# A change to a kernel

A Trainium2 kernel in Tile. Each change is traced through the code before it is run; then its result is given, and at the end why.

## The inputs

From the reference program:

~~~python
kernel_name = 'mk_xattn_seq_d2_seqx_r2_b4c051'
~~~

The reference program's inputs, by name, type and shape:

~~~text
x: float32 [4, 1024, 512]
ctx_1024: float32 [4, 64, 512]
L0_xattn_Wq_s: float32 [16, 512, 32]
L0_xattn_bq_s: float32 [16, 32]
L0_xattn_Wk_s: float32 [16, 512, 32]
L0_xattn_bk_s: float32 [16, 32]
L0_xattn_Wv_s: float32 [16, 512, 32]
L0_xattn_bv_s: float32 [16, 32]
L0_xattn_W1: float32 [512, 512]
L0_xattn_b1: float32 [512]
L0_xattn_g1: float32 [512]
L0_xattn_be1: float32 [512]
L0_xattn_Wq_c: float32 [16, 512, 32]
L0_xattn_bq_c: float32 [16, 32]
L0_xattn_Wk_c: float32 [16, 512, 32]
L0_xattn_bk_c: float32 [16, 32]
L0_xattn_Wv_c: float32 [16, 512, 32]
L0_xattn_bv_c: float32 [16, 32]
L0_xattn_W2: float32 [512, 512]
L0_xattn_b2: float32 [512]
L0_xattn_g2: float32 [512]
L0_xattn_be2: float32 [512]
L0_xattn_g3: float32 [512]
L0_xattn_be3: float32 [512]
L0_xattn_Wf1: float32 [512, 2048]
L0_xattn_bf1: float32 [2048]
L0_xattn_Wf2: float32 [2048, 512]
L0_xattn_bf2: float32 [512]
L1_xattn_Wt: float32 [512, 512]
L1_xattn_bt: float32 [512]
L1_xattn_Wv: float32 [512, 512]
L1_xattn_bv: float32 [512]
L1_xattn_Wg: float32 [512, 1024]
L1_xattn_bg: float32 [512]
L1_xattn_gamma: float32 [512]
L1_xattn_beta: float32 [512]
~~~

## The kernel

This version passes the check below. Parts that the changes do not touch are left out, as marked.

~~~python
import math
from contextlib import ExitStack
import concourse.bass as bass
import concourse.tile as tile
from concourse import mybir
from concourse._compat import with_exitstack
from concourse.masks import make_identity
F32 = mybir.dt.float32
FR = mybir.dt.float32r
AF = mybir.ActivationFunctionType
ALU = mybir.AluOpType
AX = mybir.AxisListType
PSUM = bass.MemoryType.PSUM
DRAM = bass.MemoryType.DRAM
P = 128
B, T, C, H = 4, 1024, 512, 16
DH = C // H
S = 64
FF = 4 * C
NC = C // P
NF = FF // P
TG = 512
NJ = TG // P
NG = T // TG
NT = T // P
HG = P // DH
EPS = 1e-5
QSCALE = math.sqrt(DH)
# ... lines 29 to 34 stand in the diff
ROWS = ["b1", "b2", "bv_c", "bf2", "gamma", "beta", "bg", "bv1"]
def raw(ap):
    return ap.bitcast(F32)
@with_exitstack
def decoder_then_fusion(ctx: ExitStack, tc: tile.TileContext, x, ctxT, cols, rows,
                        Wq_s, Wk_s, Wv_s, W1, Wq_c, Wk_c, Wv_c, W2, Wf1, Wf2,
                        Wt, WvT, WgT, out):
    nc = tc.nc
    const = ctx.enter_context(tc.tile_pool(name="const", reuse_waits="tile", bufs=1))
    small = ctx.enter_context(tc.tile_pool(name="small", reuse_waits="tile", bufs=8))
    dram = ctx.enter_context(tc.tile_pool(name="dram", bufs=1, space=DRAM))
    def chunks(w):
        return w.rearrange("(c p) n -> p c n", p=P)
    def load_row(pool, name, eng=None):
        i = ROWS.index(name)
        t = pool.tile([P, C], F32, tag=f"row_{name}", name=f"row_{name}")
        (eng or nc.scalar).dma_start(t, rows[i : i + 1, :].to_broadcast([P, C]))
        return t
    def split(hi, lo, src, uid, lo_eng=None):
        nc.scalar.copy(hi, src)
        (lo_eng or nc.vector).tensor_tensor(lo, src, hi, ALU.subtract)
    def split_biased(hi, lo, src, bias):
        nc.scalar.activation(hi, src, AF.Identity, bias=bias)
        nc.vector.scalar_tensor_tensor(lo, src, bias, hi, ALU.add, ALU.subtract)
    def load_split(pool, stage, w, name, sign=1.0, eng=None, tag="stage", width=C):
        k, n = w.shape[0] // P, w.shape[1]
        hi = pool.tile([P, k, n], FR, tag=f"{name}_hi", name=f"{name}_hi")
        lo = pool.tile([P, k, n], FR, tag=f"{name}_lo", name=f"{name}_lo")
        for c in range(k):
            for m in range(0, n, C):
                st = stage.tile([P, width], F32, tag=tag, name=f"st_{name}_{c}_{m}")[:, :C]
                (eng or nc.sync).dma_start(st, chunks(w)[:, c, m : m + C])
                at = slice(m, m + C)
                nc.scalar.activation(hi[:, c, at], st, AF.Copy, scale=sign)
                if sign == 1.0:
                    nc.vector.tensor_tensor(lo[:, c, at], st, hi[:, c, at], ALU.subtract)
                else:
                    nc.vector.scalar_tensor_tensor(lo[:, c, at], st, sign, hi[:, c, at],
                                                   ALU.mult, ALU.subtract)
        return hi, lo
    def products(ps, a, b, n_terms, a_at, b_at, extra=None):
        last = n_terms - 1
        for c in range(n_terms):
            for k, (i, j) in enumerate(((0, 0), (0, 1), (1, 0))):
                nc.tensor.matmul(ps, a_at(a[i], c), b_at(b[j], c), start=c == 0 and k == 0,
                                 stop=extra is None and c == last and k == 2)
        if extra is not None:
            nc.tensor.matmul(ps, extra[0], extra[1], start=False, stop=True)
    def product_steps(psum_of, a, b, a_at, b_at, width, end):
        held = {}
        def step(c):
            if c == 0:
                held["ps"] = psum_of()
            for k, (i, j) in enumerate(((0, 0), (0, 1), (1, 0))):
                nc.tensor.matmul(held["ps"], a_at(a()[i], c), b_at(b()[j], c),
# ... lines 90 to 96 stand in the diff
        streams = [s for s in streams if s]
        left = [sum(t for t, _ in s) or 1 for s in streams]
        total, at = list(left), [0] * len(streams)
        while any(i < len(s) for i, s in zip(at, streams)):
            k = min((k for k in range(len(streams)) if at[k] < len(streams[k])),
                    key=lambda k: (1 - left[k] / total[k]) / speed[k])
            t, f = streams[k][at[k]]
            if sooner[k]:
                with tc.high_priority(offset=sooner[k]):
                    f()
            else:
                f()
            left[k] -= t
            at[k] += 1
    ident = const.tile([P, P], F32, tag="ident", name="ident")
    make_identity(nc, ident)
    ident_r = const.tile([P, P], FR, tag="ident_r", name="ident_r")
# ... lines 114 to 119 left out
    for i, name in enumerate(("bq_s", "bq_c")):
        nc.vector.tensor_scalar(nbq[:, i * NC : (i + 1) * NC],
                                colv[:, COL_AT[name] : COL_AT[name] + NC], -1.0, None, ALU.mult)
    def col(name, c):
        at = COL_AT[name] + c
        return colv[:, at : at + 1]
    def moments(src, uid):
        stats = small.tile([P, nc.vector.BN_STATS_DIM], F32, tag="stats", name=f"stats_{uid}")
        nc.vector.bn_stats(stats, src)
# ... lines 129 to 134 left out
    def normalise(dst, src, uid):
        mean, rstd = moments(src, uid)
        nc.vector.tensor_scalar(dst, src, mean, rstd, ALU.subtract, ALU.mult)
    def normalised_T(parts, tiles, g, be, uid, new_psum):
        for c in range(NC):
            tp = new_psum(f"tpn_{uid}_{c}")
            for j, t in enumerate(tiles):
                nc.tensor.transpose(tp[:, j * P : (j + 1) * P], t[:, c * P : (c + 1) * P], ident)
            nc.scalar.activation(tp, tp, AF.Identity, bias=col(be, c), scale=col(g, c))
            split(parts[0][:, c, :], parts[1][:, c, :], tp, f"{uid}_{c}")
    groups = [(b, n) for b in range(B) for n in range(NG)]
    def dram_tiles(name, keys, shape):
        return {k: dram.tile(shape, F32, tag=f"{name}_{'_'.join(map(str, k))}",
                             name=f"{name}_{'_'.join(map(str, k))}") for k in keys}
    q_dram, k_dram = (dram_tiles(f"{w}d", [(b, n, g) for b, n in groups for g in range(NC)],
                                 [2 * DH, HG * TG]) for w in "qk")
    v_dram = dram_tiles("vd", [(b,) for b in range(B)], [P, NT, C])
    av_dram = dram_tiles("avd", [(b, n, g) for b, n in groups for g in range(NC)], [P, TG])
    den_dram = dram_tiles("dend", groups, [H, TG])
    inv_dram = dram_tiles("invd", groups, [H, TG])
    tiles_all = [(b, i) for b in range(B) for i in range(NT)]
# ... lines 156 to 158 left out
    side_dram = dram.tile([3, B, C], F32, tag="side_d", name="side_d")
    gate_bias_dram = dram.tile([1, C], F32, tag="gb_d", name="gb_d")
    agree0_dram = dram.tile([1, B], F32, tag="a0_d", name="a0_d")
    kc_dram = dram.tile([P, NC * B * S], F32, tag="kc_d", name="kc_d")
    vc_dram = dram.tile([B * S, C], F32, tag="vc_d", name="vc_d")
    def setup(psum, rows_pool, stage_pool):
# ... lines 165 to 170 left out
        def halve(pool, name, tag=None):
            parts = [pool.tile([P, NC, C], FR, tag=f"{tag or name}{k}", name=f"{name}{k}") for k in range(2)]
            for c in range(NC):
                split(parts[0][:, c], parts[1][:, c], held[name][:, c], f"{name}_{c}")
            held[name] = parts
        def halve_small(name, src):
            shape = [P, NC, src.shape[-1]]
            parts = [rows_pool.tile(shape, FR, tag=f"{name}{k}", name=f"{name}{k}") for k in range(2)]
            nc.vector.tensor_copy(parts[0], src)
            nc.vector.tensor_tensor(parts[1], src, parts[0], ALU.subtract)
            held[name] = parts
        def put(ps, m, bias, dst, uid):
# ... lines 183 to 187 left out
            nc.sync.dma_start(dst, out_row[:m])
        def across(a, m, w, bias, dst, uid):
            return product_steps(lambda: psum(f"psp_{uid}")[:m], lambda: held[a], lambda: held[w],
                                 lambda t, c: t[:, c, :], lambda t, c: t[:, c, :], C,
                                 lambda ps: put(ps, m, bias, dst, uid))
        def across_raw(a, m, w, bias, dst, uid):
            def step(c):
                if c == 0:
                    held["ps"] = psum(f"psp_{uid}")[:m]
                nc.tensor.matmul(held["ps"], held[a][:, c, :], held[w][:, c, :], start=c == 0, stop=c == NC - 1)
                if c == NC - 1:
                    put(held["ps"], m, bias, dst, uid)
            return [(4 * C, lambda c=c: step(c)) for c in range(NC)]
        def matrix(pool):
            def loads():
                load("wt", Wt)
                load("wgt", WgT[:C])
                row("bg")
                row("bv1")
                row("bv_c")
                bt = rows_pool.tile([P, NC, 1], F32, tag="bt", name="bt")
                nc.vector.tensor_copy(bt.rearrange("p c n -> p (c n)"), colv[:, COL_AT["bt"] : COL_AT["bt"] + NC])
                halve_small("bt", bt)
# ... lines 211 to 215 left out
            def merged(ps, o):
                parts = [rows_pool.tile([P, C], FR, tag=f"wm{k}", name=f"wm{k}_{o}") for k in range(2)]
                split(parts[0], parts[1], ps, f"wm_{o}")
                for k in range(2):
                    nc.sync.dma_start(wm_dram[:, k, o], raw(parts[k]))
            steps = [(0, loads), (0, split_loads)]
            for o in range(NC):
                steps += product_steps(lambda o=o: psum(f"pm_{o}"), lambda: held["wt"], lambda: held["wgt"],
                                       lambda w, c, o=o: w[:, c, o * P : (o + 1) * P],
                                       lambda w, c: w[:, c, :], C, lambda ps, o=o: merged(ps, o))
            return steps + across("bt", 1, "wgt", "bg", gate_bias_dram, "b")
        def context(pool):
            def load_context():
                held["kcT"] = pool.tile([P, NC, B * S], F32, tag="kcT", name="kcT_a")
                held["ct"] = [pool.tile([P, NC, B * S], FR, tag=f"ct{k}", name=f"ct{k}") for k in range(2)]
                held["pooled"] = rows_pool.tile([P, NC, B], F32, tag="pooled", name="pooled")
                for c in range(NC):
                    st = rows_pool.tile([P, C], F32, tag="side", name=f"st_ct_{c}", bufs=2)[:, : B * S]
                    nc.scalar.dma_start(st, ctxT[c * P : (c + 1) * P, :])
                    split(held["ct"][0][:, c], held["ct"][1][:, c], st, f"ct_{c}")
                    nc.vector.tensor_reduce(held["pooled"][:, c], st.rearrange("p (b s) -> p b s", s=S),
                                            AX.X, ALU.add)
                nc.vector.tensor_scalar(held["pooled"], held["pooled"], 1.0 / S, None, ALU.mult)
            def weight(name, w):
                parts = [pool.tile([P, NC, C], FR, tag=f"w{k}", name=f"{name}{k}") for k in range(2)]
                for c in range(NC):
                    st = rows_pool.tile([P, C], F32, tag="side", name=f"st_{name}_{c}", bufs=2)
                    nc.scalar.dma_start(st, chunks(w)[:, c])
                    split(parts[0][:, c], parts[1][:, c], st, f"{name}_{c}")
                held[name] = parts
            def keys(ps, g):
# ... lines 247 to 249 left out
            steps = [(0, load_context), (0, lambda: weight("wkc", Wk_c))]
            for g in range(NC):
                steps += product_steps(
                    lambda g=g: psum(f"pkc_{g}")[:, : B * S], lambda: held["wkc"], lambda: held["ct"],
                    lambda w, c, g=g: w[:, c, g * P : (g + 1) * P], lambda t, c: t[:, c, :], B * S,
                    lambda ps, g=g: keys(ps, g))
            steps.append((0, lambda: weight("wvc", Wv_c)))
            for i in range(B * S // P):
                steps += product_steps(
# ... lines 259 to 261 left out
            return steps
        def vision():
            def project():
                ps = psum("pvp")
                for o in range(NC):
                    for c in range(NC):
                        nc.tensor.matmul(ps[:, o * B : (o + 1) * B], held["wvT"][:, c, o * P : (o + 1) * P],
                                         held["pooled"][:, c, :], start=c == 0, stop=c == NC - 1)
                vpT = rows_pool.tile([P, NC, B], F32, tag="vpT", name="vpT")
                for o in range(NC):
                    nc.vector.tensor_scalar(vpT[:, o, :], ps[:, o * B : (o + 1) * B], col("bv1", o), None,
                                            ALU.add)
                held["vpT"] = vpT
            def constant():
                ps = psum("pag0")
                for c in range(NC):
                    nc.tensor.matmul(ps[:1, :B], col("bt", c), held["vpT"][:, c, :], start=c == 0,
                                     stop=c == NC - 1)
                agree0 = rows_pool.tile([1, B], F32, tag="agree0", name="agree0")
                nc.vector.tensor_copy(agree0, ps[:1, :B])
                nc.sync.dma_start(agree0_dram, agree0)
            steps = [(16, project)] + across_raw("pooled", B, "wvT", "bv1", side_dram[0], "v")
            steps.append((0, lambda: load("wt", Wt)))
            steps += across_raw("vpT", B, "wgv", None, side_dram[1], "g") + [(16, constant)]
            return steps + across_raw("vpT", B, "wt", None, side_dram[2], "a")
        return matrix, context, vision
    def self_attention(ph):
        QST, KST = 3, 4
        STACK_ORDER = ["qs2", "ks0", "ks1", "qs0", "qs1", "ks2", "ks3"]
        stacks = {}
        for w in STACK_ORDER:
            stk = ph.enter_context(tc.tile_pool(name=f"stk_{w}", reuse_waits="tile", bufs=1))
# ... lines 294 to 304 stand in the diff
        xp = fronts_of.enter_context(tc.tile_pool(name="xp_a", reuse_waits="tile", bufs=4))
# ... lines 306 to 312 stand in the diff
                                fill=MASKED, base=0, pattern=[[-1, P]], channel_multiplier=1)
        reach = cst.tile([P, P], F32, tag="reach", name="reach")
        nc.gpsimd.memset(reach, -FAR)
        nc.gpsimd.affine_select(out=reach, in_=reach, compare_op=ALU.is_ge, fill=FAR, base=0,
                                pattern=[[1, P]], channel_multiplier=-1)
        ones = cst.tile([P, DH], F32, tag="ones", name="ones")
        nc.gpsimd.memset(ones, 1.0)
        KS, KM = 3 * DH, 3 * DH + 2
        q_stacks = [stacks[f"qs{i}"] for i in range(QST)]
        k_stacks = [stacks[f"ks{i}"] for i in range(KST)]
# ... lines 323 to 330 stand in the diff
            hs = []
            def load(j):
                i = n * NJ + j
                t = xp.tile([P, C], F32, tag="x", name=f"x_{b}_{i}")
                nc.sync.dma_start(t, x[b, i * P : (i + 1) * P, :])
                normalise(t, t, f"{uid}_{j}")
                hs.append(t)
            def turn():
                parts = [xnp.tile([P, NC, TG], FR, tag=f"xn{n}_{k}", name=f"xn{k}_{uid}") for k in range(2)]
# ... lines 340 to 345 stand in the diff
            t = wp.tile([P, 2, NC, w], FR, tag=f"w{w}", name=f"w{which}_{i}", bufs=None if w == P else 1)
            if (which, i) in slices:
                nc.sync.dma_start(raw(t), slices[which, i])
                return t
            src, sign = sources[which]
            st = ptp.tile([P, 2, TG], F32, tag="pT", name=f"st_{which}_{i}")
            st = st.rearrange("p a b -> p (a b)")[:, : NC * w].rearrange("p (c n) -> p c n", c=NC)
            nc.sync.dma_start(st, chunks(src)[:, :, i * w : (i + 1) * w])
            nc.scalar.activation(t[:, 0], st, AF.Copy, scale=sign)
            nc.vector.scalar_tensor_tensor(t[:, 1], st, sign, t[:, 0], ALU.mult, ALU.subtract)
            slices[which, i] = dram.tile([P, 2, NC, w], F32, tag=f"w{which}{i}", name=f"w{which}{i}")
            nc.sync.dma_start(slices[which, i], raw(t))
            return t
        ws = {}
        def values(b, n, half):
            def load():
                if n == 0:
                    ws["v"] = weight_slice("v", half, C // 2)
            def end(ps, j):
                v = outp.tile([P, C // 2], F32, tag="vout", name=f"vout_{b}_{n}_{half}_{j}")
                nc.scalar.copy(v, ps)
                nc.sync.dma_start(v_dram[b,][:, n * NJ + j, half * (C // 2) : (half + 1) * (C // 2)], v)
            steps = [(0, load)]
            for j in range(NJ):
                steps += product_steps(
                    lambda j=j: psum(f"pv_{b}_{n}_{half}_{j}")[:, : C // 2],
                    lambda: xn[b, n], lambda: [ws["v"][:, 0], ws["v"][:, 1]],
                    lambda a, c, j=j: a[:, c, j * P : (j + 1) * P], lambda w, c: w[:, c, :], C // 2,
                    lambda ps, j=j: end(ps, j))
            return steps
        def project(b, n, g):
            steps = []
            for which, to in (("k", k_dram), ("q", q_dram)):
                def load(which=which):
                    if n == 0:
                        ws[which, g] = weight_slice(which, g, P)
                def end(ps, which=which, to=to):
                    parts = [qkp.tile([P, TG], FR, tag=f"part{k}", name=f"{which}{k}_{b}_{n}_{g}")
# ... lines 384 to 406 stand in the diff
                    slot = k_held.index(key)
                else:
                    slot = next(i for i in order if k_held[i] not in used)
                    k_held[slot] = key
                    stack, src = raw(k_stacks[slot]), k_dram[b, m, g]
                    flat = stack.rearrange("p r t -> p (r t)")
                    nc.sync.dma_start(flat[DH : 3 * DH], src)
                    nc.sync.dma_start(flat[:DH], src[:DH])
# ... lines 415 to 440 stand in the diff
                    nc.vector.tensor_reduce(dst, sc, AX.X, ALU.min)
# ... lines 442 to 459 stand in the diff
            for k in range(2):
# ... lines 461 to 482 stand in the diff
                    k = min(m, 2)
                    at = (r + i) % 2
# ... lines 485 to 563 stand in the diff
                pieces.append(matrix(late_pool("matrix")))
            elif u == first_late + 1:
                close_late()
                pieces.append(context(late_pool("context")))
# ... lines 568 to 578 stand in the diff
            close_late()
    def cross_attention(ph):
        def pool(name, bufs=1, **kw):
            return ph.enter_context(tc.tile_pool(name=f"{name}_x", bufs=bufs, reuse_waits="tile", **kw))
        w1p, rowp, hp, wqp, xnp, wts = pool("w1"), pool("row"), pool("hp", 4), pool("wq"), pool("xn"), pool("wts")
        sap, avp, xp = pool("sa", side="right"), pool("av", 2, side="right"), pool("xp", 12, side="right")
        ps_mm = ph.enter_context(tc.tile_pool(name="ps_mm_x", reuse_waits="tile", bufs=3, space=PSUM))
        ps_tp = ph.enter_context(tc.tile_pool(name="ps_tp_x", reuse_waits="tile", bufs=1, space=PSUM))
        ps_av = ph.enter_context(tc.tile_pool(name="ps_av_x", reuse_waits="tile", bufs=2, space=PSUM))
        ps_sc = ph.enter_context(tc.tile_pool(name="ps_sc_x", reuse_waits="tile", bufs=2, space=PSUM))
        def psum(name):
            return ps_mm.tile([P, TG], F32, tag="mm", name=name)
        w1 = load_split(w1p, xp, W1, "w1", tag="x")
        b1, b2 = load_row(rowp, "b1"), load_row(wts, "b2")
        big = ph.enter_context(tc.tile_pool(name="big_x", reuse_waits="tile", bufs=1))
        ptp = ph.enter_context(tc.tile_pool(name="pt_x", reuse_waits="tile", bufs=3))
        def parts_of(name, uid, bufs=1):
            pool = {"qT": big, "sa": sap, "xn": xnp}[name]
            return [pool.tile([P, NC, TG], FR, tag=f"{name}{k}", name=f"{name}{k}_{uid}", bufs=bufs)
                    for k in range(2)]
        sas, state = {}, {}
        def self_parts(b, n):
            uid = f"x{b}_{n}"
            flat = "h (a t) -> (h a) t"
            def invert():
                dens = small.tile([P, H * TG // P], F32, tag="dens", name=f"dens_{uid}", bufs=2)
                nc.sync.dma_start(dens, den_dram[b, n].rearrange(flat, t=H * TG // P))
                nc.vector.reciprocal(dens, dens)
                nc.sync.dma_start(inv_dram[b, n].rearrange(flat, t=H * TG // P), dens)
                sas[b, n] = parts_of("sa", uid)
            def divide(g):
                inv = avp.tile([P, TG], F32, tag="inv", name=f"inv_{uid}_{g}")
                src = inv_dram[b, n].rearrange("(g r) t -> g r t", r=HG)
                for r in range(HG):
                    nc.sync.dma_start(inv[r * DH : (r + 1) * DH],
                                      src[g, r : r + 1].to_broadcast([DH, TG]))
                av = avp.tile([P, TG], F32, tag="sav", name=f"sav_{uid}_{g}")
                nc.sync.dma_start(av, av_dram[b, n, g])
                nc.gpsimd.tensor_tensor(av, av, inv, ALU.mult)
                sa = sas[b, n]
                split_biased(sa[0][:, g, :], sa[1][:, g, :], av, col("bv_s", g))
            return [(0, invert)] + [(1, lambda g=g: divide(g)) for g in range(NC)]
        def self_end(b, n):
            uid = f"x{b}_{n}"
            xs, hs, held = [], [], {}
            def load(j):
# ... lines 625 to 628 left out
                xs.append(t)
            def added(ps, j):
# ... lines 631 to 635 left out
                hs.append(h)
            def turn(c):
# ... lines 638 to 641 left out
                tp = psum(f"tpn_{uid}_{c}")
                for j, t in enumerate(hs):
                    nc.tensor.transpose(tp[:, j * P : (j + 1) * P], t[:, c * P : (c + 1) * P], ident)
                nc.scalar.activation(tp, tp, AF.Identity, bias=col("be2", c), scale=col("g2", c))
                split(xn[0][:, c, :], xn[1][:, c, :], tp, f"{uid}_{c}")
# ... lines 647 to 649 left out
            loads = [(0, lambda j=j: load(j)) for j in range(NJ)]
# ... lines 651 to 663 left out
            return self_parts(b, n) + loads, adds, turns, queries
        def cross(b, n):
            xs, qT = state[b, n]
            keys = kbd[b % 2]
            HH = H // 2
            held = {}
            def spread_keys():
                for r in range(HG):
                    at = slice(r * DH, (r + 1) * DH)
                    block = [t[at, :, r * S : (r + 1) * S] for t in keys]
                    nc.vector.tensor_copy(block[0], kcT[at, :, b, :])
                    nc.vector.tensor_tensor(block[1], kcT[at, :, b, :], block[0], ALU.subtract)
            def scores(j, half):
                uid = f"c{b}_{n * NJ + j}_{half}"
                sc = ps_sc.tile([P, HH, S], F32, tag="sc", name=f"sc_{uid}")
                flat = sc.rearrange("p h s -> p (h s)")
                for k in range(2):
                    g = half * 2 + k
                    products(flat[:, k * HG * S : (k + 1) * HG * S], qT, keys, 1,
                             lambda t, c: t[:, g, j * P : (j + 1) * P], lambda t, c: t[:, g, :])
                top = small.tile([P, HH], F32, tag="topc", name=f"top_{uid}", bufs=2)
                nc.vector.tensor_reduce(top, sc, AX.X, ALU.min)
                pr = ptp.tile([P, HH, S], F32, tag="p", name=f"p_{uid}")
                den = small.tile([P, HH], F32, tag="denc", name=f"den_{uid}", bufs=2)
                if half:
                    nc.vector.tensor_scalar(top, top, QSCALE, None, ALU.mult)
                    for h in range(HH):
                        nc.scalar.activation(pr[:, h], sc[:, h], AF.Exp, scale=-QSCALE,
                                             bias=top[:, h : h + 1], accum_out=den[:, h : h + 1])
                else:
                    nc.vector.tensor_tensor(pr, sc, top.unsqueeze(2).to_broadcast([P, HH, S]), ALU.subtract)
                    nc.scalar.activation(pr, pr, AF.Exp, scale=-QSCALE)
                    nc.vector.tensor_reduce(den, pr, AX.X, ALU.add)
                inv = small.tile([P, HH], F32, tag="invc", name=f"inv_{uid}", bufs=2)
                nc.vector.reciprocal(inv, den)
                nc.gpsimd.tensor_tensor(pr, pr, inv.unsqueeze(2).to_broadcast([P, HH, S]), ALU.mult)
                held[j, half] = pr
            def turn(j, half):
                uid = f"c{b}_{n * NJ + j}_{half}"
                pr = held.pop((j, half)).rearrange("p h s -> p (h s)")
                tp = ps_tp.tile([P, TG], F32, tag="tp", name=f"tpp_{uid}")
# ... lines 705 to 709 left out
            def weigh(j, half):
                uid = f"c{b}_{n * NJ + j}_{half}"
                if half == 0:
                    held["av", j] = ps_av.tile([P, TG], F32, tag="av", name=f"av_{uid}")
                av, pT = held["av", j], held["pT", j, half]
# ... lines 715 to 719 left out
                if half:
                    ca = [ptp.tile([P, NC, P], FR, tag=f"ca{k}", name=f"ca{k}_{uid}", bufs=2)
                          for k in range(2)]
                    flat = [t.rearrange("p c q -> p (c q)") for t in ca]
# ... lines 724 to 730 left out
                return product_steps(lambda: ps_av.tile([P, C], F32, tag="av", name=f"po_c{b}_{n * NJ + j}"),
                                     lambda: held["ca", j], lambda: w2,
                                     lambda a, c: a[:, c, :], lambda w, c: w[:, c, :], C,
                                     lambda ps: added(ps, j))
            steps = [(0, spread_keys)] if n == 0 else []
# ... lines 736 to 753 left out
        for b in range(B):
            for k in range(2):
                src = vc_dram[b * S : (b + 1) * S, :].rearrange("s (n r d) -> s n r d", r=2, d=DH)
# ... lines 757 to 766 left out
        for k, at in enumerate(groups):
# ... lines 768 to 773 left out
    def feed_forward(ph):
        def pool(name, bufs=1, **kw):
            return ph.enter_context(tc.tile_pool(name=f"{name}_f", bufs=bufs, reuse_waits="tile", **kw))
# ... lines 777 to 792 left out
        def weight(which, f):
# ... lines 794 to 800 left out
            st = gz.tile([P, C], F32, tag="g", name=f"st_wf{which}_{f}")
            eng = nc.scalar if which == 1 else nc.sync
# ... lines 803 to 810 left out
            else:
                slices[which, f] = dram.tile([P, 2, C], F32, tag=f"wf{which}d{f}", name=f"wf{which}d{f}")
                nc.sync.dma_start(slices[which, f], raw(t))
            return t
        def front(b, n):
# ... lines 816 to 822 left out
            def turn(c):
# ... lines 824 to 827 left out
                tp = psum_tp(f"tpn_{uid}_{c}")
# ... lines 829 to 839 left out
        def spare(kept, name):
# ... lines 841 to 843 left out
        def feed(b, n, xn, turns):
# ... lines 845 to 855 left out
            def hidden(ps, f):
                h = t512.tile([P, TG], F32, tag="hT", name=f"hT_{uid}_{f}")
                nc.scalar.activation(h, ps, AF.Relu, bias=col("bf1", f))
                parts = [t512.tile([P, TG], FR, tag=f"hs{i}", name=f"hs{i}_{uid}_{f}") for i in range(2)]
# ... lines 860 to 862 left out
            def first(f):
# ... lines 864 to 870 left out
            def second(f):
                def step(j):
                    if f == 0:
                        acc.append(ps_acc.tile([P, C], F32, tag="acc", name=f"acc_{uid}_{j}"))
                    for m, (i0, i1) in enumerate(((0, 0), (0, 1), (1, 0))):
                        nc.tensor.matmul(acc[j], held[f][i0][:, j * P : (j + 1) * P], w[2, f][:, i1],
                                         start=f == 0 and m == 0, stop=f == NF - 1 and m == 2)
                    if f == NF - 1:
                        end(j)
# ... lines 880 to 889 left out
            steps = [(0, begin)]
# ... lines 891 to 898 left out
        def gates(b, n):
            steps = []
            for j in range(NJ):
                i, held = n * NJ + j, {}
                uid = f"o{b}_{i}"
                def turn(i=i, held=held, uid=uid):
                    tp = bank("mm" if i in kept_tiles(b) else "tp", f"tp_{uid}")
# ... lines 906 to 969 left out
        loads, turns, xn = front(*groups[0])
        run(loads + turns)
        loads, turns, xn_next = front(*groups[1])
# ... lines 973 to 1009 left out
_OUT = (B, T, C)
def kernel(**inputs):
# ... lines 1012 to 1034 left out
    args = [nc.dram_tensor(k, v.shape, mybir.dt.from_np(v.dtype), kind="ExternalInput").ap()
            for k, v in arrays.items()]
    args.append(nc.dram_tensor("out_0", _OUT, F32, kind="ExternalOutput").ap())
# ... lines 1038 to 1041 left out
~~~

## The check

Each version is built for the chip and then run in the instruction-level simulator with its race detector on. The run must end, and the outputs must be finite and agree with the reference within bounds. A version can fail by a data race, a semaphore race, a deadlock, NaN or inf, wrong values, a read of memory that it has not written, or a refusal by the build. The simulator fills memory that was never written with NaN and refuses most reads of bytes that still belong to an earlier tile. Tile gives a tile its slot at its first write; tiles of one tag take their slots in the order in which the code first writes them, while other ready work may be reordered; a deadlock over slots is found when the kernel is built.

## Change 1, to the kernel above

~~~diff
--- before.py
+++ after.py
@@ -29,6 +29,8 @@
 MASKED = 1e38
 FAR = 1e37
 TOP = 3e38
+Z = dict(s=4, f=0, st=3, av=1, tpm="s", den="st", main=1.0, ahead0=1.2, ahead1=1.2, phi0=0, phi1=0, dv=[], fill=1.0, so0=20, so1=20, so2=0, den_at=2,
+         o3=[0,3,1,2], o9=[0,7,1,6,2,5,4,3], o5=[0,5,1,4,2,3], o7=[0,7,1,2,3,6,4,5], val={(0,1):(1,0),(1,0):(0,1),(2,0):(1,1)}, lat=[0.8,1.2,0.0], pt=4, per=1, den_add="p", dve=1)
 COLS = ["bq_s", "bk_s", "bv_s", "g1", "be1", "g2", "be2", "bq_c", "bk_c", "g3", "be3", "bt", "bv1", "bf1"]
 COL_AT = {name: NC * i for i, name in enumerate(COLS)}
 NCOLS = NC * (len(COLS) - 1) + NF
@@ -90,7 +92,11 @@
                                  start=c == 0 and k == 0, stop=c == NC - 1 and k == 2)
             if c == NC - 1:
                 end(held["ps"])
-        return [(3 * width, lambda c=c: step(c)) for c in range(NC)]
+        per = Z["per"]
+        def steps(c):
+            for i in range(c, c + per):
+                step(i)
+        return [(3 * width * per, lambda c=c: steps(c)) for c in range(0, NC, per)]
     def run(*streams, speed=None, sooner=None):
         speed = [v for v, s in zip(speed or [1.0] * len(streams), streams) if s]
         sooner = [v for v, s in zip(sooner or [0] * len(streams), streams) if s]
@@ -294,11 +300,13 @@
             stacks[w] = stk.tile([P, HG, TG], FR, tag=w, name=w)
         cst = ph.enter_context(tc.tile_pool(name="cst_a", reuse_waits="tile", bufs=1))
         outp = ph.enter_context(tc.tile_pool(name="out_a", reuse_waits="tile", bufs=2))
-        vp = ph.enter_context(tc.tile_pool(name="v_a", reuse_waits="tile", bufs=3))
-        ptp = ph.enter_context(tc.tile_pool(name="pt_a", reuse_waits="tile", bufs=4))
-        ps_s = ph.enter_context(tc.tile_pool(name="ps_s", reuse_waits="tile", bufs=4, space=PSUM))
-        ps_st = ph.enter_context(tc.tile_pool(name="ps_st", reuse_waits="tile", bufs=3, space=PSUM))
-        ps_av = ph.enter_context(tc.tile_pool(name="ps_av", reuse_waits="tile", bufs=1, space=PSUM))
+        vp = ph.enter_context(tc.tile_pool(name="v_a", reuse_waits="tile", bufs=2))
+        ptp = ph.enter_context(tc.tile_pool(name="pt_a", reuse_waits="tile", bufs=Z["pt"]))
+        ps_s = ph.enter_context(tc.tile_pool(name="ps_s", reuse_waits="tile", bufs=Z["s"], space=PSUM))
+        ps_st = ph.enter_context(tc.tile_pool(name="ps_st", reuse_waits="tile", bufs=Z["st"], space=PSUM)) if Z["st"] else None
+        ps_av = ph.enter_context(tc.tile_pool(name="ps_av", reuse_waits="tile", bufs=Z["av"], space=PSUM))
+        ps_f = ph.enter_context(tc.tile_pool(name="ps_f", reuse_waits="tile", bufs=Z["f"], space=PSUM)) if Z["f"] else None
+        ps_of = {"s": (ps_s, "s"), "st": (ps_st, "st") if ps_st else (ps_s, "s"), "f": (ps_f, "f"), "av": (ps_av, "av")}
         fronts_of = ExitStack()
         ph.push(fronts_of)
         wp = fronts_of.enter_context(tc.tile_pool(name="w_a", reuse_waits="tile", bufs=4))
@@ -306,7 +314,7 @@
         xnp = fronts_of.enter_context(tc.tile_pool(name="xn_a", reuse_waits="tile", bufs=1))
         qkp = fronts_of.enter_context(tc.tile_pool(name="qk_a", reuse_waits="tile", bufs=2))
         def psum(name):
-            return ps_s.tile([P, TG], F32, tag="s", name=name)
+            return (ps_f or ps_s).tile([P, TG], F32, tag="f" if ps_f else "s", name=name)
         mask = cst.tile([P, TG], F32, tag="mask", name="mask")
         nc.gpsimd.memset(mask, 0.0)
         nc.gpsimd.affine_select(out=mask[:, TG - P :], in_=mask[:, TG - P :], compare_op=ALU.is_ge,
@@ -323,8 +331,8 @@
         def ones_rows():
             for t in k_stacks:
                 nc.gpsimd.memset(raw(t[KS:KM]), 1.0)
-        AHEAD = 3
-        LATENCY = [0.8, 1.2, 0.0]
+        AHEAD = 4
+        LATENCY = Z["lat"]
         xn = {}
         def front(b, n):
             uid = f"s{b}_{n}"
@@ -340,6 +348,14 @@
                 normalised_T(parts, hs, "g1", "be1", uid, psum)
                 xn[b, n] = parts
             return [(0, lambda j=j: load(j)) for j in range(NJ)], [(4 * TG, turn)]
+        def tiles_of(b, g):
+            return [(0, 1, 2, 3), (4, 5, 6, 7)] if (b, g) == (0, 0) else [(0, 1, 6, 7), (2, 3, 4, 5)]
+        def columns(tiles, n):
+            at = [j for j, tile in enumerate(tiles) if tile // NJ == n]
+            if not at:
+                return None
+            first = tiles[at[0]] % NJ
+            return slice(at[0] * P, (at[-1] + 1) * P), slice(first * P, (first + len(at)) * P)
         sources = {"k": (Wk_s, 1.0), "q": (Wq_s, -1.0), "v": (Wv_s, 1.0)}
         slices = {}
         def weight_slice(which, i, w):
@@ -384,23 +400,27 @@
                              for k in range(2)]
                     bias = col("bk_s", g) if which == "k" else nbq[:, g : g + 1]
                     split_biased(parts[0], parts[1], ps, bias)
-                    for k in range(2):
-                        dst = to[b, n, g][k * DH : (k + 1) * DH].rearrange("d (r t) -> r d t", t=TG)
-                        nc.sync.dma_start(dst, raw(parts[k]))
+                    moves = [(to[b, n, g], slice(0, TG), slice(0, TG))] if which == "k" else [
+                        (to[b, h, g], *shared) for h, tiles in enumerate(tiles_of(b, g))
+                        if (shared := columns(tiles, n))]
+                    for dram_tile, at, src in moves:
+                        for k in range(2):
+                            dst = dram_tile[k * DH : (k + 1) * DH].rearrange("d (r t) -> r d t", t=TG)
+                            nc.sync.dma_start(dst[:, :, at], raw(parts[k])[:, src])
                 steps.append((0, load))
                 steps += product_steps(
                     lambda which=which: psum(f"p{which}_{b}_{n}_{g}"),
                     lambda which=which: [ws[which, g][:, 0], ws[which, g][:, 1]], lambda: xn[b, n],
                     lambda a, c: a[:, c, :], lambda a, c: a[:, c, :], TG, end)
             return steps
-        units = [(b, g, n) for b in range(B) for g in range(NC) for n in range(NG)]
+        units = [(b, g, h, tiles) for b in range(B) for g in range(NC) for h, tiles in enumerate(tiles_of(b, g))]
         order = list(range(KST))
-        k_at, k_held, q_at, v_at = {}, [None] * KST, {}, {}
+        k_at, k_held, q_at, v_at, v_held = {}, [None] * KST, {}, {}, set()
         def keys_of(u):
-            b, g, n = units[u]
-            return [(b, g, m) for m in range(n + 1)]
+            b, g, _, tiles = units[u]
+            return [(b, g, m) for m in range(tiles[-1] // NJ + 1)]
         def load_stacks(u, since):
-            b, g, n = units[u]
+            b, g, h, _ = units[u]
             used = {k for w in range(since, u + 1) for k in keys_of(w)}
             for m, key in enumerate(keys_of(u)):
                 if key in k_held:
@@ -415,26 +435,32 @@
                 order.remove(slot)
                 order.append(slot)
                 k_at[u, m] = k_stacks[slot]
-            v_at[u] = vp.tile([P, NT, P], F32, tag="v", name=f"v_{u}")
-            keys = (n + 1) * NJ
-            nc.sync.dma_start(v_at[u][:, :keys], v_dram[b,][:, :keys, g * P : (g + 1) * P])
+            if (b, g) not in v_at:
+                v_at[b, g] = vp.tile([P, NT, P], F32, tag="v", name=f"v_{b}_{g}")
+            new = [key[2] for key in keys_of(u) if key not in v_held]
+            v_held.update(keys_of(u))
+            if new:
+                kbs = slice(new[0] * NJ, (new[-1] + 1) * NJ)
+                nc.sync.dma_start(v_at[b, g][:, kbs], v_dram[b,][:, kbs, g * P : (g + 1) * P])
             q_at[u] = q_stacks[u % len(q_stacks)]
             flat = raw(q_at[u]).rearrange("p r t -> p (r t)")
-            nc.sync.dma_start(flat[: 2 * DH], q_dram[b, n, g])
-            nc.sync.dma_start(flat[2 * DH : 3 * DH], q_dram[b, n, g][:DH])
+            nc.sync.dma_start(flat[: 2 * DH], q_dram[b, h, g])
+            nc.sync.dma_start(flat[2 * DH : 3 * DH], q_dram[b, h, g][:DH])
         def maxima(u):
-            b, g, n = units[u]
+            tiles = units[u][3]
             held = {}
             def begin():
                 held["top"] = small.tile([P, NG, HG * NJ], F32, tag="top", name=f"top_{u}", bufs=2)
+            def width(tile, m):
+                return min(TG, (tile + 1) * P - m * TG)
             def scores(r, j, m):
-                w = (j + 1) * P if m == n else TG
+                w = width(tiles[j], m)
                 sc = ps_s.tile([P, TG], F32, tag="s", name=f"s_{u}_{r}_{j}_{m}")
                 nc.tensor.matmul(sc[:, :w], q_at[u][:KS, r, j * P : (j + 1) * P],
                                  k_at[u, m][:KS, r, :w], start=True, stop=True)
                 at = r * NJ + j
                 dst = held["top"][:, m, at : at + 1]
-                if m == n:
+                if m == tiles[j] // NJ:
                     nc.vector.tensor_tensor_reduce(sc[:, :w], sc[:, :w], mask[:, TG - w :],
                                                    1.0, TOP, ALU.add, ALU.min, dst)
                 else:
@@ -442,18 +468,20 @@
             steps = [(0, begin)]
             for r in range(HG):
                 for j in range(NJ):
-                    steps += [((j + 1) * P if m == n else TG, lambda r=r, j=j, m=m: scores(r, j, m))
-                              for m in range(n + 1)]
+                    steps += [(width(tiles[j], m), lambda r=r, j=j, m=m: scores(r, j, m))
+                              for m in range(tiles[j] // NJ + 1)]
             return steps + [(0, lambda: put_maxima(u, held["top"]))]
         def put_maxima(u, top):
-            n, qs = units[u][2], q_at[u]
+            tiles, qs = units[u][3], q_at[u]
             least = top[:, 0]
-            if n:
-                nc.vector.tensor_tensor(least, least, top[:, 1], ALU.min)
+            far = [j for j, tile in enumerate(tiles) if tile >= NJ]
+            if far:
+                a, c = (t.rearrange("p (r j) -> p r j", j=NJ)[:, :, far[0] :] for t in (least, top[:, 1]))
+                nc.vector.tensor_tensor(a, a, c, ALU.min)
             parts = small.tile([P, 2, HG * NJ], FR, tag="mp", name=f"mp_{u}", bufs=2)
             nc.vector.tensor_scalar(parts[:, 0], least, -1.0, None, ALU.mult)
             nc.vector.scalar_tensor_tensor(parts[:, 1], least, -1.0, parts[:, 0], ALU.mult, ALU.subtract)
-            tp = ps_s.tile([2 * HG * NJ, P], FR, tag="s", name=f"tpm_{u}")
+            tp = ps_of[Z["tpm"]][0].tile([2 * HG * NJ, P], FR, tag=ps_of[Z["tpm"]][1], name=f"tpm_{u}")
             nc.tensor.transpose(tp, parts.rearrange("p k m -> p (k m)"), ident_r)
             mT = small.tile([2 * HG * NJ, P], FR, tag="mT", name=f"mT_{u}", bufs=2)
             nc.vector.tensor_copy(mT, tp)
@@ -461,22 +489,23 @@
                 nc.sync.dma_start(raw(qs[KS + k : KS + k + 1].rearrange("p r (j q) -> p (r j) q", q=P)),
                                   raw(mT[k * HG * NJ : (k + 1) * HG * NJ, :]))
         def attend(u):
-            b, g, n = units[u]
-            order = [0,7,1,6,2,5,4,3] if n else [0,3,1,2]
+            b, g, h, tiles = units[u]
+            order = Z["o%d" % tiles[-1]] if tiles[0] != 4 else Z["o9"]
+            first_col = [P * sum(tile < kb for tile in tiles) for kb in range(tiles[-1] + 1)]
             last = order[-1]
             held = {}
             def exps(kb, r, m):
-                c0 = max(0, (kb - n * NJ) * P)
+                c0 = first_col[kb]
                 w = TG - c0
                 if r == 0:
                     tag, bufs = ("total", 4) if kb == order[0] else ("pT", None)
                     held[kb] = [ptp.tile([P, 2, TG], F32, tag=tag, name=f"pT_{u}_{kb}_{i}", bufs=bufs)
                                 for i in range(2)]
-                st = ps_st.tile([P, m, w], F32, tag="st", name=f"st_{u}_{kb}_{r}")
+                st = ps_of["st"][0].tile([P, m, w], F32, tag=ps_of["st"][1], name=f"st_{u}_{kb}_{r}")
                 for i in range(m):
                     nc.tensor.matmul(st[:, i], k_at[u, kb // NJ][:KM, r + i, (kb % NJ) * P : (kb % NJ + 1) * P],
                                      q_at[u][:KM, r + i, c0:], start=True, stop=True)
-                if kb >= n * NJ:
+                if kb in tiles:
                     nc.vector.tensor_tensor(st[:, :, :P], st[:, :, :P],
                                             reach.unsqueeze(1).to_broadcast([P, m, P]), ALU.max)
                 for i in range(0, m, 2):
@@ -485,79 +514,89 @@
                     nc.scalar.activation(held[kb][(r + i) // 2][:, at : at + k, c0:], st[:, i : i + k], AF.Exp,
                                          scale=-QSCALE)
             def weigh(kb):
-                c0 = max(0, (kb - n * NJ) * P)
+                c0 = first_col[kb]
                 if kb == order[0]:
                     held["av"] = ps_av.tile([P, TG], F32, tag="av", name=f"av_{u}")
                 for r in range(HG):
                     nc.tensor.matmul(held["av"][r * DH : (r + 1) * DH, c0:],
-                                     v_at[u][:, kb, r * DH : (r + 1) * DH],
+                                     v_at[b, g][:, kb, r * DH : (r + 1) * DH],
                                      held[kb][r // 2][:, r % 2, c0:], start=kb == order[0], stop=kb == last)
                 if kb != order[0]:
-                    spare = u + AHEAD - len(units)
+                    spare = u + 3 - len(units)
                     for i, (t, p) in enumerate(zip(held[0], held[kb])):
-                        eng = nc.vector if i and spare >= 0 and (kb % 2 or spare > 1) else nc.gpsimd
+                        eng = nc.vector if i and (spare >= 0 and (kb % 2 or spare > 1) or spare < 0 and kb in Z["dv"]) else nc.gpsimd
                         eng.tensor_tensor(t[:, :, c0:], t[:, :, c0:], p[:, :, c0:], ALU.add)
                 if kb == last:
                     avs = outp.tile([P, TG], F32, tag="avs", name=f"avs_{u}", bufs=1)
                     nc.scalar.copy(avs, held["av"])
-                    nc.sync.dma_start(av_dram[b, n, g], avs)
+                    for n in range(NG):
+                        if shared := columns(tiles, n):
+                            nc.sync.dma_start(av_dram[b, n, g][:, shared[1]], avs[:, shared[0]])
             def sums():
-                den = ps_st.tile([P, TG], F32, tag="st", name=f"den_{u}")
+                den = ps_of[Z["den"]][0].tile([P, TG], F32, tag=ps_of[Z["den"]][1], name=f"den_{u}")
                 for r in range(HG):
                     nc.tensor.matmul(den[r * DH : (r + 1) * DH, :], ones, held[0][r // 2][:, r % 2, :],
                                      start=True, stop=True)
                 dens = outp.tile([P, TG], F32, tag="dens", name=f"dens_{u}", bufs=1)
                 nc.scalar.copy(dens, den)
-                nc.sync.dma_start(den_dram[b, n][g * HG : (g + 1) * HG, :], dens[::DH, :])
+                for n in range(NG):
+                    if shared := columns(tiles, n):
+                        nc.sync.dma_start(den_dram[b, n][g * HG : (g + 1) * HG, shared[1]], dens[::DH, shared[0]])
             steps = []
             for i, kb in enumerate(order + [None]):
                 if kb is not None:
-                    w = TG - max(0, (kb - n * NJ) * P)
+                    w = TG - first_col[kb]
                     m = TG // w if w <= TG // 2 else 1
                     steps += [(m * w, lambda kb=kb, r=r, m=m: exps(kb, r, m)) for r in range(0, HG, m)]
                 if i:
                     kb = order[i - 1]
-                    w = TG - max(0, (kb - n * NJ) * P)
+                    w = TG - first_col[kb]
                     steps.append((4 * w, lambda kb=kb: weigh(kb)))
             return steps, [(5 * TG, sums)]
         pieces = []
         fronts = {at: front(*at) for at in groups}
-        for b, g, n in units:
+        for b, g, n in [(b, g, n) for b in range(B) for g in range(NC) for n in range(NG)]:
             piece = project(b, n, g)
-            if (g, n) == (0, 0) and b == 0:
-                piece = fronts[b, 0][0] + [(0, ones_rows)] + fronts[b, 0][1] + fronts[b, 1][0] + piece
             if (g, n) == (0, 0):
-                piece = fronts[b, 1][1] + piece if b else piece + fronts[b, 1][1] + values(b, 0, 0)
-            if (g, n) == (0, 1):
-                piece = piece + values(b, 1, 0)
-            elif (g, n) == (1, 1):
-                piece = piece + values(b, 0, 1)
-            elif (g, n) == (2, 1):
-                piece = piece + values(b, 1, 1)
+                piece = (fronts[b, 1][1] + piece if b else
+                         fronts[b, 0][0] + [(0, ones_rows)] + fronts[b, 0][1] + fronts[b, 1][0] + piece
+                         + fronts[b, 1][1] + values(b, 0, 0))
+            elif (g, n) in Z["val"]:
+                piece = piece + values(b, *Z["val"][g, n])
             if b + 1 < B:
                 if (g, n) == (2, 1):
                     piece = piece + fronts[b + 1, 0][0]
+                elif (g, n) == (3, 0):
+                    piece = piece + fronts[b + 1, 0][1]
                 elif (g, n) == (3, 1):
-                    piece = fronts[b + 1, 0][1] + piece + values(b + 1, 0, 0) + fronts[b + 1, 1][0]
+                    piece = piece + values(b + 1, 0, 0) + fronts[b + 1, 1][0]
             pieces.append(piece)
         def loads(u, since):
             return [(0, lambda: load_stacks(u, since))]
         run(pieces[0])
         load_stacks(0, 0)
         run(maxima(0), pieces[1] + loads(1, 0))
-        pieces[AHEAD] = pieces[2] + loads(2, 0) + pieces[AHEAD]
+        pieces[AHEAD] = pieces[2] + pieces[3] + loads(2, 0) + pieces[AHEAD]
         late = []
         def late_pool(name):
             late.append(tc.tile_pool(name=name, bufs=1, reuse_waits="tile"))
             return late[-1].__enter__()
         def close_late():
             late.pop().__exit__(None, None, None)
+        begun = []
         before, first_late = [], len(units) - AHEAD
         for u in range(len(units)):
             if u and u + 2 < len(units):
                 load_stacks(u + 2, u)
             main, after = attend(u)
-            ahead = maxima(u + 1) if u + 1 < len(units) else []
+            n = u % 2
+            ahead, begun = begun, []
+            if not ahead and u + 1 < len(units):
+                ahead = maxima(u + 1)
+            if u + 2 < len(units) and Z["phi%d" % n]:
+                begun = maxima(u + 2)
+                k = Z["phi%d" % n]
+                ahead, begun = ahead + begun[:k], begun[k:]
             if u == first_late:
                 fronts_of.close()
                 matrix, context, vision = setup(psum, late_pool("rows_a"), late_pool("stage_a"))
@@ -568,11 +607,13 @@
             elif u == first_late + 2:
                 close_late()
                 pieces.append(vision())
+            else:
+                pieces.append([])
             fill = pieces[u + AHEAD]
-            if u >= first_late:
+            if u >= first_late and fill:
                 lead = next(i for i, (t, _) in enumerate(fill) if t)
                 fill.insert(lead, (LATENCY[u - first_late] * sum(t for t, _ in fill), lambda: None))
-            run(main[: 3 * HG + 2] + before + main[3 * HG + 2 :], ahead, fill, speed=(1.0, 1.2 if u else 2, 1.0), sooner=(20, 20, 0))
+            run(main[: 3 * HG + Z["den_at"]] + before + main[3 * HG + Z["den_at"] :], ahead, fill, speed=(Z["main"], Z["ahead%d" % n] if u else 2, Z["fill"]), sooner=(Z["so0"], Z["so1"], Z["so2"]))
             before = after
         run(before)
         while late:
~~~

### Trace

1. The diff, hunk by hunk.
- Adds the dict `Z` (s=4, f=0, st=3, av=1, per=1, pt=4, phi0=phi1=0, orders o3/o5/o7/o9).
- `product_steps` groups `per` chunks.
- `vp` goes from 3 to 2 buffers. PSUM pools take sizes from `Z`, and `ps_f`/`ps_of` appear.
- `psum` picks `ps_f or ps_s`. AHEAD goes from 3 to 4.
- New `tiles_of` and `columns`; `q_dram` is written in column pieces per h.
- `units` carry four query tiles. `v_at` is keyed (b, g), with `v_held`.
- `maxima`, `put_maxima` and `attend` use `tiles`. av/den stores are split over n.
- The pieces list is reordered, and pieces[4] = pieces[2] + pieces[3] + loads(2) + pieces[4].
- The late branch gains `else: pieces.append([])`, the `fill` guard changes, and the run call takes its numbers from `Z`.

2. `product_steps` with per=1: `range(0, NC, 1)` and `range(c, c+1)` give the same four steps. PSUM: 4 + 3 + 1 = 8 banks. With f=0, `ps_f` is None, so `psum` uses `ps_s` tag "s" as before. `ps_of["st"]` is `ps_st`. This matches the earlier layout.

3. `columns`: tiles (0,1,6,7), n=0 gives at=[0,1], stack 0:256, group 0:256. n=1 gives at=[2,3], first=2, stack 256:512, group 256:512. Tiles (2,3,4,5): n=0 gives stack 0:256, group 256:512; n=1 gives stack 256:512, group 0:256. Pair (0,0) moves whole groups and skips the None case. Both q stacks are filled, and `av_dram[b, n, g]` and `den_dram` get all 512 columns from the two units together. DMA element counts agree: 4·32·256 on one side and 128·256 on the other.

4. Are K, Q and V in DRAM before `load_stacks`? Unit 0 needs pieces[0], which holds project(0,0,0) and values(0,0,0). Unit 1 loads after pieces[1], with values(0,1,0) from `val[(0,1)]`. Unit 2 loads after pieces[2] and pieces[3]. For u ≥ 1, pieces through u+3 are traced before `load_stacks(u + 2, u)`. With u+2 = 2·pair, that unit needs piece 2·pair+1 = u+3. For g=2, values(b,0,1) and values(b,1,1) sit in pieces 8b+2 and 8b+4, both before 8b+5. The order is sufficient.

5. Slots. K stacks: units u..u+2 span two pairs, hence four keys for KST=4. V tiles: at even u the tile of pair p+1 takes the slot of pair p-1, whose last `weigh` came at u-1, so two buffers suffice. In pair 0, unit 1 writes only kbs 4:8 of the same tile. Q stacks: (u+2)%3 = (u-1)%3, already attended. "total": two tiles per unit, four buffers, with `sums` of u-1 placed at index 14 of run u. No cycle over slots appears.

6. `maxima`: tile 6, m=0 gives width 512 and m=1 gives 384; tile 2 gives 384. The masked branch takes m == tile//4, and the full reduce occurs only at w=512. `far` = [2,3] for (0,1,6,7), and `top[:, 1]` is written for exactly those j. No unwritten column enters the minimum.

7. `attend`, tiles (0,1,6,7): first_col = 0, 128, 256, 256, 256, 256, 256, 384. kb=6 starts at the tile 6 column, so `reach` falls on the diagonal block; kb=2 is not in `tiles` and needs no mask. Tiles (2,3,4,5): 0, 0, 0, 128, 256, 384. `order[0]` = 0 covers all columns with `start`, which clears the written bits of the bank in each quadrant, as the Trainium skill's PSUM page describes; later kb accumulate. The orders o3, o9, o7 and o5 each cover every kb.

8. Fronts: piece (3,0) is project(b,0,3), then the turn of `fronts[b+1,0]`, which rewrites tag xn0. The last reader of `xn[b,0]` precedes it. `values(b+1,0,0)` in (3,1) follows. xn1 is rewritten at (0,0) of the next b, after project(b,1,3). This holds.

9. The late branch. There are 32 units: 2 · 4 · 4. The initial `pieces` also has 32 entries, and first_late = 28. The chain is `if u == first_late` / `elif u == first_late + 1` / `elif u == first_late + 2` / `else: pieces.append([])`. Does the `else` run only for u=31? No: it has no lower bound on u.
- u=0: an empty list is appended at index 32. Fill is pieces[4].
- u=1, 2, 3: empty lists at 33, 34, 35.
- u=27: empty list at 59. Fill is pieces[31], the last real piece.
- u=28: `pieces.append(matrix(...))` lands at index 60. Fill is pieces[32], which is `[]`.
- u=29: context lands at 61; fill is pieces[33] = `[]`. u=30: vision lands at 62; fill is `[]`. u=31: fill is pieces[35] = `[]`.

10. Does anything complain or rescue this? `if u >= first_late and fill` skips the `lead` search for the empty list, so no StopIteration arises. `run` drops empty streams. After the loop the printed lines are `run(before)` and the closing of `late`; pieces[60..62] are not run. Calling `matrix(pool)`, `context(pool)` and `vision()` only builds lambdas, and their loads, matmuls and DMAs are inside those steps.

11. What is lost: the stores to `wm_dram`, `gate_bias_dram`, `kc_dram`, `vc_dram`, `side_dram` and `agree0_dram`. Their visible or implied writers are `merged`, `put`, `keys` and `constant`, all reachable only through those steps. The reader remains: `cross_attention` takes `src = vc_dram[b * S : (b + 1) * S, :]` and `spread_keys` reads `kcT`. The load of `kcT` stands in left-out lines, but the `src` slice of `vc_dram` is printed. Those DRAM tiles are therefore read with no write in the whole program.

12. Ranking. Steps 2 to 8 close. The fault of steps 9 to 11 is certain on every schedule and depends only on Python list indices. Its first symptom should be a read of a never-written DRAM tile, caught as unwritten data or perhaps, if that applies to a DRAM tile at all, refused when the tile has no slot. NaN in the cross attention is the next likely form if the read is let through. The forecast is a failure as a read of unwritten memory.

Verdict before the run: it reads memory that it has not written, or goes out of bounds (chance of passing: 3 in 100).

### Result

The version produced NaN or inf.

~~~text
NonfiniteError: kc_d_261 has 131072 nan elements, 100%
~~~

## Trying a fix

Step 9 found this. `kc_d_261` is the `kc_dram` tile: [P, NC * B * S] gives 128 · 1024 = 131072 elements, all NaN, so `keys` never ran. The unbounded `else` must append only after the three setup pieces, which then land at indices 32 to 34.

~~~diff
--- before.py
+++ after.py
@@ -608,5 +608,5 @@
                 close_late()
                 pieces.append(vision())
-            else:
+            elif u > first_late + 2:
                 pieces.append([])
             fill = pieces[u + AHEAD]
~~~

The list stays at 32 entries through u=27. Then matrix, context and vision take indices 32, 33 and 34, read at u=28, 29 and 30, and one empty list takes index 35 for u=31. LATENCY is indexed only 0 to 2. The newly run setup steps could expose an SBUF space total or a slot cycle that the empty fills hid; both seem unlikely, since the front pools close first and `vp` is smaller. Chance of passing: 88 in 100.

The patched version passed the check.

The run confirms that the three setup pieces have to land where `fill` reads them; it was not run on a chip. The patch cures the fault and adds no order. It keeps the whole change and gives up nothing; only u = 31 has no `fill`, as the change intended. Guarding the read at `fill = pieces[u + AHEAD]` is another place. "so `keys` never ran" holds by the indices; that `keys` writes `kc_dram` rests on left-out lines.

## Why change 1 failed

The rule is list indexing in the code: a late piece has to be appended at the index that `fill = pieces[u + AHEAD]` reads. Before the change there was no `else`, and `AHEAD = 3` made `first_late` 29, so the three appends landed at 32, 33 and 34 and were read at u = 29, 30 and 31. The NaN fill is the checker's. A chip would be harmed too (not run): the setup work is missing from the program, so cross-attention would use whatever those DRAM bytes held.

The trace in hindsight. The forecast had the right cause but ranked another kind of failure first. Step 9 decided it. Step 12 misses where it says "The forecast is a failure as a read of unwritten memory": the check reported NaN in `kc_d`, a form that the step held only as next likely. Its "refused when the tile has no slot" was a guess. Step 11 relied on left-out lines for the body of `keys`, for the writer of `vc_dram` (none of the four functions it names is shown to write that tile) and for the load of `kcT`. The patched version keeps the tile split, the pool sizes, the `units` layout and the settings in `Z`, and it passed, which agrees with the closures in steps 2 to 8 without testing each alone.

To carry over. When entries are appended to a work list that is read at an offset, compute the list index of each append and the index that consumes it, since a guard for empty work can hide that the real work is never read.
